# A change to a kernel

A Trainium2 kernel in raw Bass for eight cores. Each change is traced through the code before it is run; then its result is given, and at the end why.

## The inputs

From the reference program:

~~~python
kernel_name = 'mk_perceiver_d2_seqx_r2_b8dc39'
~~~

The reference program's inputs, by name, type and shape, before any split over the cores:

~~~text
x: float32 [4, 128, 512]
ctx_1024: float32 [4, 2048, 512]
mask_1_bf0: bool [1]
L0_xattn_W1: float32 [512, 512]
L0_xattn_b1: float32 [512]
L0_xattn_W2: float32 [512, 512]
L0_xattn_b2: float32 [512]
L0_xattn_W3: float32 [512, 512]
L0_attn_beta: float32 [16]
L0_attn_Wq: float32 [512, 512]
L0_attn_bq: float32 [512]
L0_attn_Wk: float32 [512, 512]
L0_attn_bk: float32 [512]
L0_attn_Wv: float32 [512, 512]
L0_attn_bv: float32 [512]
L0_attn_Wo: float32 [512, 512]
L0_attn_bo: float32 [512]
L0_ffn_Wg: float32 [8, 512]
L0_ffn_W1: float32 [8, 1024, 512]
L0_ffn_W2: float32 [8, 1024, 512]
L0_ffn_W3: float32 [8, 512, 1024]
L1_xattn_Wq: float32 [512, 512]
L1_xattn_Wk: float32 [512, 512]
L1_xattn_Wv: float32 [512, 512]
L1_xattn_Wo: float32 [512, 512]
L1_attn_W_qkv: float32 [3072, 512]
L1_attn_b_qkv: float32 [3072]
L1_attn_W_o: float32 [512, 1024]
L1_attn_b_o: float32 [512]
L1_ffn_w1: float32 [2048, 512]
L1_ffn_b1: float32 [2048]
L1_ffn_w2: float32 [512, 2048]
L1_ffn_b2: float32 [512]
~~~

## The kernel

This version passes the check below. Parts that the changes do not touch are left out, as marked.

~~~python
from contextlib import ExitStack
import concourse.bass as bass
from concourse import mybir
from concourse.alu_op_type import AluOpType as ALU
ACT = mybir.ActivationFunctionType
AX = mybir.AxisListType.X
F32 = mybir.dt.float32
F32R = mybir.dt.float32r
BF16 = mybir.dt.bfloat16
NCORES = 8
P = 128
D = 512
KC = D // P
NB = 4
OWN = NB - 1
SK = 2048
CH = 512
NCH = SK // CH
HC = CH // 2
NHC = SK // HC
# ... lines 21 to 35 left out
def build(nc, a, out, stages=LAST):
    ctx = ExitStack()
    with ctx:
        def sb(name, shape, dt=F32):
            return ctx.enter_context(nc.sbuf_tensor(name, shape, dt))
        def sem(name):
            return ctx.enter_context(nc.semaphore(name))
# ... lines 43 to 45 left out
        Y = sb("Y", [P, NB, D])
# ... lines 47 to 52 left out
        ident = sb("ident", [P, P])
        identb = sb("identb", [P, P], BF16)
        caus = sb("caus", [P, P])
        ones = sb("ones", [P, P])
# ... lines 57 to 62 left out
        bcol = sb("bcol", [P, 32])
        seen = sb("seen", [P, NB])
        side = sb("side", [P, 2])
        PS = ctx.enter_context(nc.psum_tensor("PS", [P, 8 * 512], F32))
        def bank(i, n=1):
            return PS[:, 512 * i:512 * (i + n)]
        def ar(kb, n):
            return AR[:, kb * KB:(kb + n) * KB]
        def tl(kb, n):
            return TL[:, kb * KB:(kb + n) * KB]
        def v3(ap, n):
            return ap.rearrange("p (a n) -> p a n", a=n)
        def rr(kb, n):
            return RR[:, kb * KB:(kb + n) * KB]
        def arr(kb, n):
            return ARR[:, (kb - 40) * KB:(kb - 40 + n) * KB]
        b1c, b2c = bcol[:, 0:4], bcol[:, 4:8]
        bqc, bkc = bcol[:, 8:16], bcol[:, 16:24]
        XT = v3(tl(0, 8), KC)
        BI = tl(8, 8)
        x_own, y_own = X[:, OWN, :], Y[:, OWN, :]
        own = slice(OWN, OWN + 1)
        a_ct = [ar(k, 8).rearrange("p (h k n) -> p h k n", h=2, k=KC) for k in (0, 8, 16, 96)]
        NRAW, NSPL, NFH = 3, 4, 6
        a_cn = [v3(x, 4) for x in (ar(24, 8), ar(32, 8), tl(0, 8))]
        a_nh = [v3(arr(k, 4), 2) for k in (48, 64, 104, 112)]
        a_nl = [v3(arr(k + 4, 4), 2) for k in (48, 64, 104, 112)]
        a_wa, a_wb = v3(ar(56, 8), KC), v3(ar(64, 8), KC)
        a_p = ar(72, 8)
# ... lines 92 to 105 stand in the diff
        a_ch = [v3(rr(16 + 8 * i, 4), KC) for i in range(NHR)]
        a_cl = [v3(rr(20 + 8 * i, 4), KC) for i in range(NHR)]
        a_qb = sb("a_qb", [P, NB])
        a_mx = sb("a_mx", [P, 2 * NB])
        a_m = sb("a_m", [P, NB])
        a_bias = sb("a_bias", [P, NB])
        a_rs = sb("a_rs", [P, 2 * NB])
        a_ri = sb("a_ri", [P, 2 * NB])
        b_w = [v3(ar(k, 8), KC) for k in (0, 8, 16, 96)]
        b_zf, b_s1, b_s2, b_s3 = ar(48, 10), ar(58, 10), ar(68, 10), ar(78, 10)
        b_z = v3(b_zf, NB + 1)
        b_pr = v3(b_s1[:, D:(NB + 1) * D], NB)
        b_beta = sb("b_beta", [P, 2 * H0])
# ... lines 119 to 217 left out
        x_landed = [sem(f"x_landed{i}") for i in range(2)]
# ... lines 219 to 222 left out
        ln_done = sem("ln_done")
        ln_turned = sem("ln_turned")
# ... lines 225 to 229 left out
        aw_landed = [sem(f"a_w{i}_landed") for i in range(2)]
        ab_landed = sem("a_b_landed")
        act_landed = [sem(f"a_ct{i}_landed") for i in range(4)]
        acn_landed = [sem(f"a_cn{i}_landed") for i in range(NRAW)]
        a_nhd = sem("a_cn_hi_done")
        a_nld = sem("a_cn_lo_done")
# ... lines 236 to 247 stand in the diff
        a_s = sem("a_s")
        a_nb = sem("a_nb")
# ... lines 250 to 345 left out
        block = ctx.enter_context(nc.Block())
        @block.sync
# ... lines 348 to 357 stand in the diff
                    sp.wait_ge(a_cld, 2 * (n - NCH + 1))
                sp.dma_start(a_ct[c], a["ctx_t"][n]).then_inc(act_landed[c], 16)
            def a_load_n(b, c):
                m = NCH * b + c
                if m >= NRAW:
                    ob, oc = divmod(m - NRAW, NCH)
                    if oc < NCH - 1:
                        sp.wait_ge(a_nld, NFH * ob + 2 * oc + 2)
# ... lines 366 to 372 stand in the diff
                a_load_n(0, c)
            for c in range(NCH):
                a_load_t(1, c)
            for b in range(NB):
# ... lines 377 to 381 left out
                a_load_n(b, 3)
                if b + 1 < NB:
# ... lines 384 to 390 stand in the diff
                    sp.dma_start(b_beta[:, 0:H0], a["beta"].partition_broadcast(P)).then_inc(bb_landed, 16)
                    sp.dma_start(seen[:, :], a["seen"]).then_inc(bb_landed, 16)
                    sp.dma_start(side[:, :], a["side"]).then_inc(bb_landed, 16)
                    sp.dma_start(c_wg[:, :, :], a["wgt"]).then_inc(cg_landed, 16)
            if stages >= 2:
                sp.wait_ge(a_cld, NHC * NB)
# ... lines 397 to 425 left out
            if stages >= 4:
# ... lines 427 to 433 left out
                sp.wait_ge(d_cld, NHC)
# ... lines 435 to 460 left out
        def _(pool):
            pool.memset(ident[:, :], 0.0).then_inc(const_step, 1)
            pool.memset(caus[:, :], 0.0).then_inc(const_step, 1)
            pool.memset(ones[:, :], 1.0).then_inc(const_ready, 1)
# ... lines 465 to 472 left out
            pool.tensor_copy(identb[:, :], ident[:, :]).then_inc(const_ready, 1)
# ... lines 474 to 493 left out
        def _(pe):
            def turn(n, ts):
                for t in ts:
                    pe.wait_ge(ln_done, NB * n + t + 1)
                    for c in range(KC):
                        last = pe.transpose(bank(c)[:, P * t:P * (t + 1)], Y[:, t, P * c:P * (c + 1)], ident[:, :])
                last.then_inc(ln_turned, 1)
            def turn_own(n, b):
                pe.wait_ge(ln_done, 2 * NB + n + 1)
                for c in range(KC):
                    last = pe.transpose(bank(b)[:, P * c:P * (c + 1)], y_own[:, P * c:P * (c + 1)], ident[:, :])
                last.then_inc(ln_turned, 1)
            def keep_clock(i, n):
                for _ in range(n):
                    pe.matmul(bank(i)[:, 0:P], ident[:, :], ident[:, :], start=True, stop=True)
            def gemm(dst, lhs, rhs, k):
                for i in range(k):
                    last = pe.matmul(dst, lhs(i), rhs(i), start=(i == 0), stop=(i == k - 1))
                return last
            def three(dst, k, lh, ll, rh, rl, split=None):
                for i in range(k):
                    if split is not None:
                        pe.wait_ge(a_lod, split + i + 1)
                    pe.matmul(dst, lh(i), rh(i), start=(i == 0), stop=False)
                    pe.matmul(dst, lh(i), rl(i), start=False, stop=False)
                    last = pe.matmul(dst, ll(i), rh(i), start=False, stop=(i == k - 1))
# ... lines 520 to 551 stand in the diff
                        three(bank(c)[:, HC * h:HC * (h + 1)], KC, lambda i: a_qh[:, i, tk], lambda i: a_ql[:, i, tk],
                              lambda i: a_ch[n % NHR][:, i, :], lambda i: a_cl[n % NHR][:, i, :]).then_inc(a_s, 1)
            def a_turn(b):
                for g in range(4):
# ... lines 556 to 558 left out
                    elif b and g == 0:
                        pe.wait_ge(a_phd, 4 * b)
                    elif b:
                        pe.wait_ge(a_pld, 3 * (b - 1) + g + 1)
                    for j in range(4):
                        last = pe.transpose(bank(ATB[g])[:, P * j:P * (j + 1)],
# ... lines 565 to 571 stand in the diff
                    pe.wait_ge(a_pld, 3 * b + j // 2 + 1)
                    pe.wait_ge(a_nld, NFH * b + j + 1)
# ... lines 574 to 581 left out
                pe.wait_ge(acn_landed[m % NRAW], 16 * (m // NRAW + 1))
                for i in range(4):
# ... lines 584 to 589 stand in the diff
                a_mix(b - 1)
                a_turn(b)
            def a_turn_out(ts):
                pe.wait_ge(a_o, ts[-1] + 1)
                for c in range(KC):
                    for t in ts:
                        last = pe.transpose(bank(c)[:, P * t:P * (t + 1)], a_ao[:, t, P * c:P * (c + 1)], ident[:, :])
                last.then_inc(o_turned, 1)
            def a_project(t, split=None):
                tk = slice(P * t, P * (t + 1))
                three(bank(AOB[t]), KC, lambda i: a_oh[:, i, tk], lambda i: a_ol[:, i, tk], lambda i: a_vh[:, i, :],
# ... lines 601 to 607 stand in the diff
            a_project(2)
            a_project(OWN, A_O + KC)
            if stages >= 2:
                turn(1, (0, 1))
            if stages >= 2:
                pe.wait_ge(xt_act, 1)
                for n, (m, t) in enumerate(B_ORDER):
                    if n == 2:
                        turn(1, (2, 3))
# ... lines 617 to 620 left out
                    gemm(bank(b_bank(m, t)), lambda i: XT[:, i, P * t:P * (t + 1)], lambda i: b_w[m][:, i, :], KC) \
# ... lines 622 to 635 left out
                gemm(bank(1), lambda i: XO[:, i, :], lambda i: b_w[3][:, i, :], KC).then_inc(proj_done, 1)
            if stages >= 3:
# ... lines 638 to 641 left out
                gemm(bank(6)[:, 0:NE], lambda i: XO[:, i, :], lambda i: c_wg[:, i, :], KC).then_inc(c_gate, 1)
# ... lines 643 to 679 left out
            if stages >= 4:
                c_out(NU - 2)
                def d_scores(i):
# ... lines 683 to 688 left out
                    for j in range(4):
                        rows = slice(DH0 * j, DH0 * (j + 1))
# ... lines 691 to 698 left out
                for n in range(NUN):
# ... lines 700 to 732 left out
                    if n == D_TOT and stages >= 5:
                        pe.wait_ge(d_uev, 8)
                        pe.wait_ge(q_abs, 2 * NA)
                        pe.matmul(bank(7)[:, 0:2 * NA], ones[:, :], q_sum[:, :], start=True, stop=True).then_inc(q_tot, 1)
# ... lines 737 to 742 left out
                def d_turned_scores(s):
# ... lines 744 to 759 left out
                    for k in range(4):
                        for j in range(4):
                            rows, keys = slice(DH0 * j, DH0 * (j + 1)), slice(CH * c + P * k, CH * c + P * (k + 1))
# ... lines 763 to 808 left out
            if stages >= 5:
# ... lines 810 to 822 left out
                for g in range(4):
                    for j in range(4):
                        h = e_head(g, j)
                        rows = slice(DH1 * (h % 2), DH1 * (h % 2) + DH1)
# ... lines 827 to 831 left out
                for f in range(2):
                    half = slice(D * f, D * (f + 1))
                    three(bank(5 + f), KC, lambda i: c_xh[:, i, :], lambda i: c_xl[:, i, :],
                          lambda i: e_vh[:, i, half], lambda i: e_vl[:, i, half]).then_inc(e_pj, 1)
# ... lines 836 to 875 left out
        def _(act):
            def copy(dst, src):
                return act.activation(dst, src, ACT.Copy)
            roots = [0]
            def take_root(t=own):
# ... lines 881 to 908 stand in the diff
                if n >= NHR:
                    act.wait_ge(a_s, n - NHR + 1)
                copy(a_ch[n % NHR], a_ct[c][:, n % 2, :, :]).then_inc(a_chd, 1)
# ... lines 912 to 914 left out
            def a_high_rows(n):
                m = NCH * (n // NFH) + n % NFH // 2
                act.wait_ge(acn_landed[m % NRAW], 16 * (m // NRAW + 1))
                if n >= NSPL:
# ... lines 919 to 935 stand in the diff
                    a_high(NHC * b + 5)
                    a_high_rows(NFH * (b - 1) + 0)
                    a_high(NHC * b + 6)
                    a_high_rows(NFH * (b - 1) + 1)
                    a_high(NHC * b + 7)
                    for j in range(2, NFH):
                        a_high_rows(NFH * (b - 1) + j)
                if b + 1 < NB:
# ... lines 944 to 950 stand in the diff
                if b:
                    act.wait_ge(a_t, 4 * b)
# ... lines 953 to 958 stand in the diff
                for g in range(4):
                    act.wait_ge(a_t, 4 * b + g + 1)
                    copy(a_ph[:, 4 * g:4 * g + 4, :] if g < 3 else a_pt, v3(bank(ATB[g]), 4)).then_inc(a_phd, 1)
            def a_high_out(n, ts):
                cols = slice(P * ts[0], P * (ts[-1] + 1))
                act.wait_ge(o_turned, n)
                for c in range(KC):
                    copy(a_oh[:, c, cols], bank(c)[:, cols]).then_inc(a_hid, 1)
# ... lines 967 to 973 left out
            if stages >= 2:
                take_root(slice(0, 2))
# ... lines 976 to 982 stand in the diff
                    cols = b_part(m)
                    act.wait_ge(b_zs, m + 1)
                    act.activation(b_s1[:, cols], b_zf[:, cols], ACT.Abs).then_inc(b_u, 1)
                    act.wait_ge(b_u, 2 * m + 1)
                    act.activation(b_s1[:, cols], b_s1[:, cols], ACT.Exp, scale=-1.0).then_inc(b_u, 1)
                    act.wait_ge(b_u, 2 * m + 2)
                    act.activation(b_s2[:, cols], b_s1[:, cols], ACT.Copy, bias=1.0).then_inc(b_w1p, 1)
                def b_log(m):
                    cols = b_part(m)
                    act.wait_ge(b_w1p, m + 1)
                    act.activation(b_s3[:, cols], b_s2[:, cols], ACT.Ln).then_inc(b_ln, 1)
# ... lines 994 to 996 left out
            if stages >= 3:
                def c_high(u):
# ... lines 999 to 1001 left out
                    copy(c_wh[u % NWS], c_w12[u % N12]).then_inc(c_hid, 1)
                def c_high_down(u):
# ... lines 1004 to 1006 left out
                    copy(c_3h[u % 2], c_w3[u % N3]).then_inc(c_3hd, 1)
                def c_high_gated(u):
# ... lines 1009 to 1011 left out
                    copy(c_gh[u % 2], v3(bank(2 + u % 2)[:, 0:HU], 2)).then_inc(c_ghd, 1)
                def d_high_weights(i):
                    act.wait_ge(w_landed[1 + i], W_D)
                    act.wait_ge(c_h, NU - 1 + i)
                    copy(d_wh[i], d_w[i]).then_inc(d_whd, 1)
                def d_high(n):
# ... lines 1018 to 1021 left out
                    copy(d_ch[n % 2], d_ct[c % 3][:, n % 2, :, :]).then_inc(d_chd, 1)
# ... lines 1023 to 1026 left out
                copy(c_xh, XO[:, :, :]).then_inc(c_xhd, 1)
# ... lines 1028 to 1048 left out
            if stages >= 4:
# ... lines 1050 to 1053 left out
                def d_shift(g):
                    act.wait_ge(d_mt, g + 1)
                    copy(d_mr[:, g, :], bank(7)[:, P * g:P * (g + 1)]).then_inc(d_mrd, 1)
                for n in range(NUN):
# ... lines 1058 to 1060 left out
                    if m:
                        copy(d_v[:, 2 * h + j, :], b).then_inc(d_uev, 1)
                    else:
                        copy(d_kt[:, 2 * j:2 * j + 2, HC * h:HC * (h + 1)], v3(b, 2)).then_inc(d_uev, 1)
# ... lines 1065 to 1069 left out
                    if n == NUN - 3:
                        copy(d_one, ones[:, :]).then_inc(d_oned, 1)
                    if n >= NUN - 2:
                        d_shift(n - NUN + 2)
                def d_weights(s):
# ... lines 1075 to 1078 left out
                    for half in range(2):
                        if half and s % NCH == 0 and s:
                            g = s // NCH - 1
                            act.wait_ge(d_mixed, 16 * (g + 1))
                            copy(d_xo[:, g, :], bank(6)[:, P * g:P * (g + 1)]).then_inc(d_ocd, 1)
                        act.activation(d_pt[s % NPT][:, 2 * half:2 * half + 2, :, :].rearrange("p j k n -> p (j k n)"),
                                       bank(d_pair(2 * s + half), 2), ACT.Exp, scale=float(DH0) ** -0.5).then_inc(d_exp, 1)
# ... lines 1086 to 1089 left out
            if stages >= 5:
                take_root()
                act.wait_ge(xo_done, 4)
                copy(c_xh, XO[:, :, :]).then_inc(c_xhd, 1)
                act.wait_ge(w_landed[2], W_E)
                for i in range(KC):
                    copy(e_vh[:, i, :], e_w[2][:, i, :]).then_inc(d_whd, 1)
# ... lines 1097 to 1101 left out
                copy(e_zt[:, 0:4, :], v3(bank(2), 4)).then_inc(e_zev, 1)
            if stages >= 6:
# ... lines 1104 to 1115 left out
                def f_take(f):
                    act.wait_ge(f_t, f + 1)
                    copy(f_ht[:, 4 * f:4 * f + 4, :], v3(bank(f).bitcast(BF16)[:, 0:D], 4)).then_inc(f_htd, 1)
# ... lines 1119 to 1124 left out
        def _(v):
# ... lines 1126 to 1143 left out
            def statistics(t):
                link(v.bn_stats(st[:, t, :], X[:, t, :]))
                link(v.bn_aggr(mv[:, t, :], st[:, t, :]))
            def layernorm(ts, rms=None):
                t = slice(ts[0], ts[-1] + 1)
                if rms is None:
                    root_of = v.tensor_scalar(rstd[:, t], mv[:, t, 1], 1e-5, 0.25, ALU.add, ALU.mult)
                else:
                    root_of = v.tensor_scalar(rstd[:, t], mv[:, t, 1], 0.25 * (1.0 + rms), 0.25 * rms * 1e-5,
                                              ALU.mult, ALU.add)
                inverse_root(root_of, t)
                for t in ts:
                    v.tensor_scalar(Y[:, t, :], X[:, t, :], mv[:, t, 0:1], rstd[:, t:t + 1],
                                    ALU.subtract, ALU.mult).then_inc(ln_done, 1)
            def take_own(turned, n, b):
                v.wait_ge(turned, n)
                v.tensor_copy(XO[:, :, :], v3(bank(b), KC)).then_inc(xo_done, 1)
            def add_own(n, b):
                v.wait_ge(proj_done, n)
                v.tensor_tensor(x_own, x_own, bank(b), ALU.add).then_inc(x_added, 1)
# ... lines 1164 to 1207 stand in the diff
                v.wait_ge(a_nhd, n + 1)
                v.tensor_tensor(a_nl[n % NSPL], a_cn[m % NRAW][:, 2 * (n % 2):2 * (n % 2) + 2, :],
                                a_nh[n % NSPL].bitcast(F32), ALU.subtract).then_inc(a_nld, 1)
            def a_take(b):
                link(v.tensor_tensor(a_ri[:, NB + b:NB + b + 1], a_rs[:, 2 * b:2 * b + 1],
                                     a_rs[:, 2 * b + 1:2 * b + 2], ALU.add))
                link(v.reciprocal(a_ri[:, b:b + 1], a_ri[:, NB + b:NB + b + 1]))
                v.wait_ge(a_pv, A_MIX * (b + 1))
                v.tensor_scalar(a_ao[:, b, :], bank(4), a_ri[:, b:b + 1], None, ALU.mult).then_inc(a_o, 1)
            def a_low_turned(b, g):
                ph = a_ph[:, 4 * g:4 * g + 4, :]
                v.wait_ge(a_phd, 4 * b + g + 1)
                v.tensor_tensor(a_pl[:, 4 * g:4 * g + 4, :], v3(bank(ATB[g]), 4), ph.bitcast(F32), ALU.subtract) \
                    .then_inc(a_pld, 1)
            for b in range(NB):
                if b:
                    a_low(NHC * b + 4)
                    a_low(NHC * b + 5)
                    a_low_rows(NFH * (b - 1) + 0)
                    a_low(NHC * b + 6)
                    a_low(NHC * b + 7)
                    for j in range(1, NSPL if b == OWN else NFH):
                        a_low_rows(NFH * (b - 1) + j)
                for f in range(2):
# ... lines 1232 to 1237 stand in the diff
                                ALU.subtract, ALU.mult).then_inc(a_nb, 1)
# ... lines 1239 to 1248 stand in the diff
                    a_take(OWN - 1)
                a_low_turned(b, 0)
                a_low_turned(b, 1)
                if b + 1 < NB:
                    a_low(NHC * (b + 1) + 2)
                a_low_turned(b, 2)
                if b + 1 < NB:
                    a_low(NHC * (b + 1) + 3)
# ... lines 1257 to 1259 left out
            def a_low_out(n, ts):
                cols = slice(P * ts[0], P * (ts[-1] + 1))
                for c in range(KC):
                    v.wait_ge(a_hid, A_O + n + c + 1)
                    v.tensor_tensor(a_ol[:, c, cols], bank(c)[:, cols], a_oh[:, c, cols].bitcast(F32), ALU.subtract) \
                        .then_inc(a_lod, 1)
            def a_add(t):
                v.wait_ge(proj_done, t + 1)
                v.tensor_tensor(X[:, t, :], X[:, t, :], bank(AOB[t]), ALU.add).then_inc(x_added, 1)
# ... lines 1269 to 1288 left out
            if stages >= 2:
                v.wait_ge(ln_done, 2 * NB)
                link(v.tensor_tensor(x_own, x_own, BI[:, 3 * D:4 * D], ALU.add))
                def b_add(i):
                    m, t = B_ORDER[i]
                    v.wait_ge(b_p, i + 1)
                    v.tensor_tensor(b_z[:, i, :], bank(b_bank(m, t)), BI[:, D * m:D * (m + 1)], ALU.add).then_inc(b_zq, 1)
                def b_scale(i, n):
# ... lines 1297 to 1299 left out
                    v.tensor_tensor(z4, z4, sc, ALU.mult).then_inc(b_zs, 1)
# ... lines 1301 to 1340 left out
                for t in range(NB):
                    v.wait_ge(b_p, NB + 1 + t + 1)
                    v.tensor_tensor(b_pr[:, t, :].rearrange("p (h d) -> p h d", h=H0),
                                    att[:, t, :].unsqueeze(2).broadcast_to([P, H0, DH0]),
                                    bank(b_bank(2, t)).rearrange("p (h d) -> p h d", h=H0), ALU.mult).then_inc(b_o, 1)
                def c_low(u):
                    v.wait_ge(c_hid, u + 1)
                    v.tensor_tensor(c_wl[u % NWS], c_w12[u % N12], c_wh[u % NWS].bitcast(F32), ALU.subtract) \
                        .then_inc(c_lod, 1)
                def c_low_down(u):
                    v.wait_ge(c_3hd, u + 1)
                    v.tensor_tensor(c_3l[u % 2], c_w3[u % N3], c_3h[u % 2].bitcast(F32), ALU.subtract).then_inc(c_3ld, 1)
                def c_low_gated(u):
                    v.wait_ge(c_ghd, u + 1)
                    v.tensor_tensor(c_gl[u % 2], v3(bank(2 + u % 2)[:, 0:HU], 2), c_gh[u % 2].bitcast(F32),
                                    ALU.subtract).then_inc(c_gtd, 1)
# ... lines 1357 to 1360 left out
                if stages >= 3:
                    c_low(1)
# ... lines 1363 to 1369 stand in the diff
                v.wait_ge(const_ready, N_CONST)
                gt, oh, g2, wt = c_k[:, 0, :], [c_k[:, 1, :], c_k[:, 2, :]], c_k[:, 3, :], c_k[:, 4, :]
                top = [c_s[:, 0:1], c_s[:, 1:2]]
                at = c_s[:, 2:3]
                link(v.tensor_copy(gt, bank(6)[:, 0:NE]))
                src = gt
                for i in range(2):
                    link(v.tensor_reduce(top[i], src, AX, ALU.max))
                    link(v.tensor_scalar(oh[i], src, top[i], None, ALU.is_equal))
                    link(v.tensor_tensor(oh[i], oh[i], rev8[:, :], ALU.mult))
                    link(v.tensor_reduce(at, oh[i], AX, ALU.max))
                    link(v.tensor_scalar(oh[i], oh[i], at, None, ALU.is_equal))
                    if i == 0:
                        link(v.scalar_tensor_tensor(g2, oh[0], NEG, gt, ALU.mult, ALU.add))
                        src = g2
                v.tensor_tensor(c_s[:, 3:4], top[1], top[0], ALU.subtract).then_inc(c_diff, 1)
# ... lines 1386 to 1390 left out
                def d_low_weights(i):
                    v.wait_ge(d_whd, i + 1)
                    v.tensor_tensor(d_wl[i], d_w[i], d_wh[i].bitcast(F32), ALU.subtract).then_inc(d_wld, 1)
                def d_low(n):
# ... lines 1395 to 1397 left out
                    v.tensor_tensor(d_cl[n % 2], d_ct[n // 2 % 3][:, n % 2, :, :], d_ch[n % 2].bitcast(F32),
                                    ALU.subtract).then_inc(d_cld, 1)
                for u in range(NU):
# ... lines 1401 to 1403 left out
                    v.tensor_tensor(c_g, c_sg, bank(u % 2)[:, HU:2 * HU], ALU.mult).then_inc(c_gd, 1)
# ... lines 1405 to 1424 left out
            if stages >= 4:
                statistics(OWN)
                layernorm([OWN])
                def q_means():
                    v.wait_ge(q_tot, 1)
                    link(v.tensor_reduce(wmean[:, :], bank(7)[:, 0:2 * NA].rearrange("p (i k) -> p i k", i=2), AX, ALU.add))
                    v.tensor_scalar(wmean[:, :], wmean[:, :], 1.0 / (D * FF), 1e-5, ALU.mult, ALU.max).then_inc(q_mean, 1)
# ... lines 1432 to 1434 left out
                def q_ternary(k):
# ... lines 1436 to 1440 left out
                    v.scalar_tensor_tensor(t, w, q_cut[:, 2 + i:3 + i], t, ALU.is_ge, ALU.add).then_inc(q_done, 1)
                def d_most(i):
# ... lines 1443 to 1450 left out
                    if c == NCH - 1:
                        heads = slice(4 * g, 4 * g + 4)
# ... lines 1453 to 1455 left out
                        v.wait_ge(d_nmd, g + 1)
                        v.tensor_copy(d_nx[:, g, :].rearrange("p (j n) -> p j n", j=4),
# ... lines 1458 to 1464 stand in the diff
                    if n in D_S:
                        d_most(D_S[n])
                    if n % 4 == 3 and n // 4 + 2 < NHC:
# ... lines 1468 to 1473 left out
                def d_partial(s):
# ... lines 1475 to 1478 left out
                    half = d_half[s % 2]
# ... lines 1480 to 1482 left out
                    v.tensor_tensor(d_ps[s % 2], half[:, :, 0, :], half[:, :, 1, :], ALU.add).then_inc(d_psd, 1)
                def d_divide(g):
                    cols = slice(P * g, P * (g + 1))
                    v.wait_ge(d_sumd, 16 * (g + 1))
                    v.reciprocal(d_inv[:, cols], bank(7)[:, cols]).then_inc(d_invd, 1)
# ... lines 1488 to 1492 left out
                    v.tensor_tensor(d_xo[:, g, :], d_xo[:, g, :] if g < KC - 1 else bank(6)[:, cols], d_inv[:, cols],
                                    ALU.mult).then_inc(d_o, 1)
# ... lines 1495 to 1500 left out
                d_divide(KC - 1)
# ... lines 1502 to 1508 stand in the diff
                    v.wait_ge(d_whd, 2 + i + 1)
                    v.tensor_tensor(e_vl[:, i, :], e_w[2][:, i, :], e_vh[:, i, :].bitcast(F32), ALU.subtract) \
                        .then_inc(d_wld, 1)
                v.wait_ge(eb_landed, 32)
                for m, (dst, bias, done) in enumerate(((e_qt, bqc, e_qd), (e_kt, bkc, e_kd))):
                    for f in range(2):
                        v.wait_ge(e_pj, 2 * m + f + 1)
                        v.tensor_tensor(dst[:, 4 * f:4 * f + 4, :], v3(bank(2 * m + f), 4),
                                        bias[:, 4 * f:4 * f + 4].unsqueeze(2).broadcast_to([P, 4, P]),
                                        ALU.add).then_inc(done, 1)
# ... lines 1519 to 1521 left out
                for g in range(4):
                    v.wait_ge(e_s, g + 1)
                    eg = e_e[:, 4 * g:4 * g + 4, :]
                    v.tensor_tensor(eg, v3(bank(SB[g]), 4), caus[:, :].unsqueeze(1).broadcast_to([P, 4, P]),
                                    ALU.add).then_inc(e_m, 1)
                    v.wait_ge(e_m, g + 1)
                    v.tensor_reduce(e_nm[:, 4 * g:4 * g + 4], eg, AX, ALU.max, negate=True).then_inc(e_mx, 1)
                for f in range(2):
                    half = slice(D * f, D * (f + 1))
# ... lines 1531 to 1536 left out
                    v.tensor_tensor(v4, v4, ri.unsqueeze(3).broadcast_to([P, 4, 2, DH1]), ALU.mult).then_inc(e_vs, 1)
                v.wait_ge(ln_done, 2 * NB + 3)
# ... lines 1539 to 1543 left out
            if stages >= 6:
                layernorm([OWN], rms=1e-5)
                v.wait_ge(ln_done, 2 * NB + 4)
# ... lines 1547 to 1555 left out
                v.tensor_scalar(f_yb, y_own, MAGIC, None, ALU.subtract).then_inc(f_ybd, 1)
# ... lines 1557 to 1567 left out
                for f in range(4):
                    part = slice(512 * f, 512 * (f + 1))
                    v.wait_ge(f_m1, f + 1)
                    v.scalar_tensor_tensor(f_h[:, part], bank(f), f_s[:, 5:6], f_b1[:, part],
                                           ALU.mult, ALU.add).then_inc(f_hd, 1)
# ... lines 1573 to 1581 left out
                v.tensor_scalar(f_s[:, 13:14], f_s[:, 11:12], 127.0, rstd[:, own], ALU.mult, ALU.mult).then_inc(f_scd, 1)
# ... lines 1583 to 1595 left out
                v.scalar_tensor_tensor(f_x, bank(4)[:, 0:DH], f_s[:, 12:13], f_x, ALU.mult, ALU.add).then_inc(x_added, 1)
def kernel(**inputs):
# ... lines 1598 to 1601 left out
    def rows(w):
        return w.reshape(-1, P, w.shape[1]).transpose(1, 0, 2)
    def columns(v):
        return v.reshape(-1, P).T
    qkv = a["L1_attn_W_qkv"].reshape(DQ, 3, D)
    bqkv = a["L1_attn_b_qkv"].reshape(DQ, 3)
    def up(name):
# ... lines 1609 to 1615 stand in the diff
        "l0a_w": np.stack([rows(a[f"L0_attn_W{n}"].T) for n in "qkvo"]),
        "l0a_bq": a["L0_attn_bq"], "l0a_bk": a["L0_attn_bk"], "l0a_bv": a["L0_attn_bv"], "l0a_bo": a["L0_attn_bo"],
        "wgt": rows(a["L0_ffn_Wg"].T),
        "moe_w12": np.concatenate([up("L0_ffn_W1"), up("L0_ffn_W2")], axis=3), "moe_w3": down,
        "l1x_w": np.stack([rows(a[f"L1_xattn_W{n}"].T) for n in "qkvo"]),
        "l1a_w": np.stack([rows(qkv[:, i].T) for i in range(3)]),
        "l1a_bv": bqkv[:, 2], "l1a_bo": a["L1_attn_b_o"], "l1a_wo": rows(a["L1_attn_W_o"].T),
        "w1t_f": rows(a["L1_ffn_w1"].T), "w2t_f": rows(a["L1_ffn_w2"].T),
# ... lines 1624 to 1649 left out
~~~

## The check

Each version is built for the chip and then run in the instruction-level simulator with its race detector on. The run must end, and the outputs must be finite and agree with the reference within bounds. A version can fail by a data race, a semaphore race, a deadlock, NaN or inf, wrong values, a read of memory that it has not written, or a refusal by the build. The simulator fills memory that was never written with NaN and refuses most reads of bytes that still belong to an earlier tile.

## Change 1, to the kernel above

~~~diff
--- before.py
+++ after.py
@@ -92,14 +92,13 @@
         a_ph, a_pl, a_pt = v3(arr(80, 6), 12), v3(arr(40, 6), 12), v3(ar(86, 2), 4)
         ATB = (5, 6, 7, 5)
         AOB = (5, 6, 7, 4)
-        a_qt, a_ao = v3(ar(88, 8), KC), v3(ar(88, 8), NB)
-        a_xh, a_xl = v3(rr(0, 8), KC), v3(rr(8, 8), KC)
-        a_qh, a_ql = a_xh, a_xl
-        a_th, a_tl = v3(rr(32, 8), KC), v3(rr(40, 8), KC)
-        a_wh = [[v3(rr(16 + 8 * m + 4 * i, 2), KC) for i in range(2)] for m in range(2)]
-        a_wl = [[v3(rr(18 + 8 * m + 4 * i, 2), KC) for i in range(2)] for m in range(2)]
-        def a_place(m, oc):
-            return 1 + oc + 2 * m + 2 * (oc >= 2)
+        a_ao = v3(ar(88, 8), NB)
+        a_w1h, a_w1l, a_w2h, a_w2l = [v3(rr(8 * i, 8), KC) for i in range(4)]
+        a_mh, a_ml = v3(arr(80, 8), KC), v3(arr(88, 8), KC)
+        a_xh, a_xl = v3(arr(104, 8), KC), v3(arr(112, 8), KC)
+        a_qh, a_ql = v3(rr(0, 8), KC), v3(rr(8, 8), KC)
+        a_prod = sb("a_prod", [P, KC])
+        a_w2b, a_w1b, a_bb = [sb(n, [P, w]) for n, w in (("a_w2b", KC), ("a_w1b", KC), ("a_bb", 1))]
         a_vh, a_vl = v3(rr(16, 8), KC), v3(rr(24, 8), KC)
         a_oh, a_ol = v3(rr(32, 8), KC), v3(rr(40, 8), KC)
         NHR = 4
@@ -236,12 +235,15 @@
         a_q = sem("a_q")
         a_whd = sem("a_wh_done")
         a_wld = sem("a_wl_done")
-        a_qev = sem("a_qev")
+        a_qev = sem("a_bias_products_taken")
         a_hid = sem("a_hi_done")
         a_lod = sem("a_lo_done")
-        A_X, A_T, A_Q, A_O = 0, KC, 2 * KC, 3 * KC
+        A_X = (KC, 2 * KC + 2)
+        A_Q = (KC + 2, 2 * KC + 4)
+        A_O = 3 * KC + 4
+        A_SPLIT = 4
         a_qpd = sem("a_qpd")
-        a_qbd = sem("a_qb_done")
+        a_qbd = sem("a_bias_products_done")
         a_qbe = sem("a_qb_taken")
         a_chd = sem("a_ch_done")
         a_cld = sem("a_cl_done")
@@ -348,10 +350,12 @@
         def _(sp):
             for i in range(2):
                 two = slice(2 * i, 2 * i + 2)
+                sp.dma_start(a_wa[:, two, :], a["w1n"][:, two, :]).then_inc(aw_landed[i], 16)
+                sp.dma_start(a_wb[:, two, :], a["w2n"][:, two, :]).then_inc(aw_landed[i], 16)
+            sp.dma_start(bcol[:, :], a["bcols"]).then_inc(ab_landed, 16)
+            for i in range(2):
+                two = slice(2 * i, 2 * i + 2)
                 sp.dma_start(X[:, two, :], a["x"][two].rearrange("b p d -> p b d")).then_inc(x_landed[i], 16)
-            sp.dma_start(a_wa, a["w1t"]).then_inc(aw_landed[0], 16)
-            sp.dma_start(bcol[:, :], a["bcols"]).then_inc(ab_landed, 16)
-            sp.dma_start(a_wb, a["w2n"]).then_inc(aw_landed[1], 16)
             def a_load_t(b, c):
                 n = NCH * b + c
                 if b:
@@ -366,7 +370,7 @@
                     else:
                         sp.wait_ge(a_pv, A_MIX * (ob + 1))
                 sp.dma_start(a_cn[m % NRAW], a["ctx_n"][m]).then_inc(acn_landed[m % NRAW], 16)
-            sp.wait_ge(aw_landed[1], 16)
+            sp.wait_ge(x_landed[0], 16)
             for c in range(NCH):
                 a_load_t(0, c)
             for c in range(NCH - 1):
@@ -384,7 +388,8 @@
                     a_load_n(b + 1, 0)
                     a_load_n(b + 1, 1)
                 if b == 1:
-                    sp.wait_ge(a_wld, a_place(0, KC - 1))
+                    sp.wait_ge(a_wld, A_SPLIT)
+                    sp.wait_ge(a_qbd, 2)
                     sp.dma_start(a_wa, a["w3t"]).then_inc(aw_landed[0], 16)
                     for i, name in enumerate(("l0a_bq", "l0a_bk", "l0a_bv", "l0a_bo")):
                         sp.dma_start(BI[:, D * i:D * (i + 1)], a[name].partition_broadcast(P)).then_inc(bb_landed, 16)
@@ -520,32 +525,64 @@
                 return last
             pe.wait_ge(const_ready, N_CONST)
             keep_clock(7, 20)
-            turn(0, (0, 1))
-            keep_clock(7, 10)
-            pe.wait_ge(ln_done, NB)
-            for c in range(KC):
-                for t in range(2, NB):
-                    last = pe.transpose(bank(c)[:, P * t:P * (t + 1)], Y[:, t, P * c:P * (c + 1)], ident[:, :])
-                last.then_inc(ln_turned, 1)
-            for oc in range(KC):
-                pe.wait_ge(a_wld, a_place(0, oc))
-                three(bank(4 + oc), KC, lambda i: a_wh[0][oc % 2][:, i, :], lambda i: a_wl[0][oc % 2][:, i, :],
-                      lambda i: a_xh[:, i, :], lambda i: a_xl[:, i, :], A_X if oc == 0 else None).then_inc(a_q, 1)
-            for oc in range(KC):
-                pe.wait_ge(a_wld, a_place(1, oc))
-                three(bank(oc), KC, lambda i: a_wh[1][oc % 2][:, i, :], lambda i: a_wl[1][oc % 2][:, i, :],
-                      lambda i: a_th[:, i, :], lambda i: a_tl[:, i, :], A_T if oc == 0 else None).then_inc(a_qpd, 1)
+            def a_product(half):
+                pe.wait_ge(a_wld, 2 * half + 2)
+                for xb in range(KC):
+                    rows = slice(P * xb, P * (xb + 1))
+                    for i in (2 * half, 2 * half + 1):
+                        pe.matmul(bank(4 + xb), a_w1h[:, i, rows], a_w2h[:, i, :], start=(i == 0), stop=False)
+                        pe.matmul(bank(4 + xb), a_w1h[:, i, rows], a_w2l[:, i, :], start=False, stop=False)
+                        last = pe.matmul(bank(4 + xb), a_w1l[:, i, rows], a_w2h[:, i, :], start=False,
+                                         stop=(i == KC - 1))
+                    if half:
+                        last.then_inc(a_q, 1)
+            def a_bias(b, w, col):
+                for c in range(KC):
+                    last = gemm(bank(b)[:, c:c + 1], lambda i: w[:, i, P * c:P * (c + 1)], lambda i: col[:, i:i + 1], KC)
+                return last
+            def a_turn_x(half):
+                pe.wait_ge(ln_done, 2 * half + 2)
+                for p in range(2):
+                    for c in (2 * p, 2 * p + 1):
+                        for t in range(2):
+                            at = 2 * P * (c % 2) + P * t
+                            last = pe.transpose(bank(2 * half + p)[:, at:at + P],
+                                                Y[:, 2 * half + t, P * c:P * (c + 1)], ident[:, :])
+                    last.then_inc(ln_turned, 1)
+            def q_at(half, cb):
+                return bank(4 + cb)[:, 0:2 * P] if half == 0 else bank(6 + cb // 2)[:, 2 * P * (cb % 2):2 * P * (cb % 2 + 1)]
+            def a_queries(half):
+                tk = slice(2 * P * half, 2 * P * (half + 1))
+                pe.wait_ge(a_lod, A_X[half] + 2)
+                for cb in range(KC):
+                    cols = slice(P * cb, P * (cb + 1))
+                    three(q_at(half, cb), KC, lambda i: a_mh[:, i, cols], lambda i: a_ml[:, i, cols],
+                          lambda i: a_xh[:, i, tk], lambda i: a_xl[:, i, tk]).then_inc(a_qpd, 1)
+            def a_query_bias(t):
+                for i in range(KC):
+                    for k, x in enumerate((a_xh, a_xl)):
+                        last = pe.matmul(bank(4)[:, t:t + 1], x[:, i, P * t:P * (t + 1)].bitcast(F32), a_w1b[:, i:i + 1],
+                                         start=(i == 0 and k == 0), stop=(i == KC - 1 and k == 1))
+                return last
+            a_product(0)
             pe.wait_ge(ab_landed, 16)
-            for t in range(NB):
-                last = gemm(bank(4)[:, t:t + 1], lambda i: a_qt[:, i, P * t:P * (t + 1)],
-                            lambda i: b2c[:, i:i + 1], KC)
-            last.then_inc(a_qbd, 1)
-            pe.wait_ge(a_lod, A_Q + KC)
+            a_bias(2, a_wb, b1c).then_inc(a_qbd, 1)
+            a_product(1)
+            a_turn_x(0)
+            a_bias(3, a_wa, b2c)
+            pe.wait_ge(a_qev, 1)
+            gemm(bank(3)[:, KC:KC + 1], lambda i: ones[:, :], lambda i: a_prod[:, i:i + 1], KC).then_inc(a_qbd, 1)
+            a_queries(0)
+            pe.wait_ge(a_qev, 3)
+            a_turn_x(1)
+            pe.wait_ge(a_lod, A_Q[0] + KC)
             def a_scores(b):
                 tk = slice(P * b, P * (b + 1))
                 for c in range(NCH):
                     if b:
                         pe.wait_ge(a_exp, 2 * (b - 1) + 1 + c // 2)
+                    elif c == 2:
+                        pe.wait_ge(a_lod, A_X[1] + 2)
                     for h in range(2):
                         n = NHC * b + 2 * c + h
                         pe.wait_ge(a_cld, n + 1)
@@ -565,7 +602,7 @@
                                             a_p[:, CH * g + P * j:CH * g + P * (j + 1)], ident[:, :])
                     last.then_inc(a_t, 1)
             def a_mix(b):
-                pe.wait_ge(a_qbe, 1)
+                pe.wait_ge(a_qbe, 2)
                 if b:
                     pe.wait_ge(a_o, b)
                 for j in range(NFH):
@@ -584,6 +621,13 @@
                     last = pe.matmul(bank(4), a_pt[:, i, :], a_cn[m % NRAW][:, i, :], start=False, stop=(i == 3))
                 last.then_inc(a_pv, 1)
             a_scores(0)
+            a_query_bias(0).then_inc(a_qbd, 1)
+            a_queries(1)
+            pe.wait_ge(a_qbe, 1)
+            for t in range(1, NB):
+                last = a_query_bias(t)
+            last.then_inc(a_qbd, 1)
+            pe.wait_ge(a_lod, A_Q[1] + KC)
             a_turn(0)
             for b in range(1, NB):
                 a_scores(b)
@@ -601,7 +645,7 @@
                       lambda i: a_vl[:, i, :], split).then_inc(proj_done, 1)
             a_turn_out(range(OWN))
             a_mix(OWN)
-            pe.wait_ge(a_wld, 2 * KC + 1)
+            pe.wait_ge(a_wld, A_SPLIT + 1)
             a_project(0, A_O)
             a_project(1)
             a_turn_out([OWN])
@@ -881,28 +925,33 @@
                 roots[0] += 1
                 act.wait_ge(root_asked, roots[0])
                 act.activation(root[:, t], rstd[:, t], ACT.Sqrt).then_inc(root_done, 1)
+            for half in range(2):
+                two = slice(2 * half, 2 * half + 2)
+                act.wait_ge(aw_landed[half], 32)
+                copy(a_w1h[:, two, :], a_wa[:, two, :]).then_inc(a_whd, 1)
+                copy(a_w2h[:, two, :], a_wb[:, two, :]).then_inc(a_whd, 1)
             take_root(slice(0, 2))
+            for xb in range(KC):
+                act.wait_ge(a_q, xb + 1)
+                copy(a_mh[:, xb, :], bank(4 + xb)).then_inc(a_hid, 1)
+            def a_high_x(half):
+                tk = slice(2 * P * half, 2 * P * (half + 1))
+                for p in range(2):
+                    act.wait_ge(ln_turned, 2 * half + p + 1)
+                    copy(a_xh[:, 2 * p:2 * p + 2, tk], v3(bank(2 * half + p), 2)).then_inc(a_hid, 1)
+            def a_high_queries(half):
+                tk = slice(2 * P * half, 2 * P * (half + 1))
+                act.wait_ge(a_qev, 2)
+                for cb in range(KC):
+                    if half == 0:
+                        act.wait_ge(a_qpd, cb + 1)
+                        src = bank(4 + cb)[:, 0:2 * P]
+                    else:
+                        act.wait_ge(a_qpd, KC + 2 * (cb // 2) + 2)
+                        src = bank(6 + cb // 2)[:, 2 * P * (cb % 2):2 * P * (cb % 2 + 1)]
+                    act.activation(a_qh[:, cb, tk], src, ACT.Identity, bias=a_w2b[:, cb:cb + 1]).then_inc(a_hid, 1)
+            a_high_x(0)
             take_root(slice(2, NB))
-            def a_high_weights(m, oc):
-                act.wait_ge(aw_landed[m], 16)
-                if oc >= 2:
-                    act.wait_ge(a_qpd if m else a_q, oc - 1)
-                copy(a_wh[m][oc % 2], (a_wa, a_wb)[m][:, :, P * oc:P * (oc + 1)]).then_inc(a_whd, 1)
-            a_high_weights(0, 0)
-            a_high_weights(0, 1)
-            for c in range(KC):
-                act.wait_ge(ln_turned, c + 2)
-                copy(a_xh[:, c, :], bank(c)).then_inc(a_hid, 1)
-            a_high_weights(1, 0)
-            a_high_weights(1, 1)
-            act.wait_ge(ab_landed, 16)
-            for oc in range(KC):
-                act.wait_ge(a_q, oc + 1)
-                act.activation(a_qt[:, oc, :], bank(4 + oc), ACT.Identity, bias=b1c[:, oc:oc + 1]).then_inc(a_qev, 1)
-                act.wait_ge(a_qev, oc + 1)
-                copy(a_th[:, oc, :], a_qt[:, oc, :]).then_inc(a_hid, 1)
-                if oc < 2:
-                    a_high_weights(0, oc + 2)
             def a_high(n):
                 c = n // 2 % NCH
                 act.wait_ge(act_landed[c], 16 * (n // NHC + 1))
@@ -919,17 +968,11 @@
                     act.wait_ge(a_pv, a_eaten(n - NSPL))
                 copy(a_nh[n % NSPL], a_cn[m % NRAW][:, 2 * (n % 2):2 * (n % 2) + 2, :]).then_inc(a_nhd, 1)
             a_high(0)
-            for oc in range(KC):
-                act.wait_ge(a_qpd, oc + 1)
-                copy(a_qh[:, oc, :], bank(oc)).then_inc(a_hid, 1)
-                if oc < 2:
-                    a_high_weights(1, oc + 2)
+            a_high_queries(0)
             a_high(1)
-            for n in range(2, NHR):
+            a_high_x(1)
+            for n in range(2, NHC):
                 a_high(n)
-            for n in range(NHR, NHC):
-                a_high(n)
-            act.wait_ge(a_wld, 2 * KC)
             for b in range(NB):
                 if b:
                     a_high(NHC * b + 4)
@@ -944,7 +987,7 @@
                     for n in range(NHR):
                         a_high(NHC * (b + 1) + n)
                 if b == OWN:
-                    act.wait_ge(aw_landed[0], 32)
+                    act.wait_ge(aw_landed[0], 48)
                     act.wait_ge(a_s, NHC * NB)
                     copy(a_vh, a_wa).then_inc(a_whd, 1)
                 act.wait_ge(a_nb, b + 1)
@@ -953,6 +996,10 @@
                 for f in range(2):
                     act.activation(a_p[:, 1024 * f:1024 * (f + 1)], bank(2 * f, 2), ACT.Exp, bias=a_bias[:, b:b + 1],
                                    scale=1.0 / 32, accum_out=a_rs[:, 2 * b + f:2 * b + f + 1]).then_inc(a_exp, 1)
+                if b == 0:
+                    a_high_queries(1)
+                    act.wait_ge(a_wld, A_SPLIT)
+                    act.wait_ge(a_qbd, 4)
                 if b == OWN:
                     for j in range(NSPL):
                         a_high_rows(NFH * OWN + j)
@@ -976,7 +1023,7 @@
                 for i in range(2):
                     if i:
                         take_root(slice(2, 4))
-                    act.wait_ge(ln_turned, KC + 2 + i)
+                    act.wait_ge(ln_turned, KC + 1 + i)
                     half = slice(2 * P * i, 2 * P * (i + 1))
                     copy(XT[:, :, half], v3(bank(0, 4), KC)[:, :, half]).then_inc(xt_act, 1)
                 def b_exp(m):
@@ -1164,44 +1211,53 @@
                 v.wait_ge(x_added, n)
                 statistics(OWN)
             everything = list(range(NB))
-            for i in range(2):
-                v.wait_ge(x_landed[i], 16)
-                statistics(2 * i)
-                statistics(2 * i + 1)
-                layernorm(everything[2 * i:2 * i + 2])
-            def a_low_weights(m, oc):
-                v.wait_ge(a_whd, a_place(m, oc))
-                v.tensor_tensor(a_wl[m][oc % 2], (a_wa, a_wb)[m][:, :, P * oc:P * (oc + 1)],
-                                a_wh[m][oc % 2].bitcast(F32), ALU.subtract).then_inc(a_wld, 1)
-            a_low_weights(0, 0)
-            for c in range(KC):
-                v.wait_ge(a_hid, A_X + c + 1)
-                v.tensor_tensor(a_xl[:, c, :], bank(c), a_xh[:, c, :].bitcast(F32), ALU.subtract).then_inc(a_lod, 1)
-            a_low_weights(0, 1)
-            a_low_weights(1, 0)
-            a_low_weights(1, 1)
-            for oc in range(KC):
-                v.wait_ge(a_hid, A_T + oc + 1)
-                v.tensor_tensor(a_tl[:, oc, :], a_qt[:, oc, :], a_th[:, oc, :].bitcast(F32), ALU.subtract) \
-                    .then_inc(a_lod, 1)
-                if oc < 2:
-                    a_low_weights(0, oc + 2)
+            for half in range(2):
+                two = slice(2 * half, 2 * half + 2)
+                for m, (raw, hi, lo) in enumerate(((a_wa, a_w1h, a_w1l), (a_wb, a_w2h, a_w2l))):
+                    v.wait_ge(a_whd, 2 * half + m + 1)
+                    v.tensor_tensor(lo[:, two, :], raw[:, two, :], hi[:, two, :].bitcast(F32), ALU.subtract) \
+                        .then_inc(a_wld, 1)
+            v.wait_ge(ab_landed, 16)
+            v.tensor_tensor(a_prod[:, :], b1c, b2c, ALU.mult).then_inc(a_qev, 1)
+            def a_normal(half):
+                v.wait_ge(x_landed[half], 16)
+                statistics(2 * half)
+                statistics(2 * half + 1)
+                layernorm(everything[2 * half:2 * half + 2])
+            def a_low_x(half):
+                tk = slice(2 * P * half, 2 * P * (half + 1))
+                for p in range(2):
+                    v.wait_ge(a_hid, A_X[half] + p + 1)
+                    v.tensor_tensor(a_xl[:, 2 * p:2 * p + 2, tk], v3(bank(2 * half + p), 2),
+                                    a_xh[:, 2 * p:2 * p + 2, tk].bitcast(F32), ALU.subtract).then_inc(a_lod, 1)
+            def a_low_queries(half):
+                tk = slice(2 * P * half, 2 * P * (half + 1))
+                for cb in range(KC):
+                    src = bank(4 + cb)[:, 0:2 * P] if half == 0 else \
+                        bank(6 + cb // 2)[:, 2 * P * (cb % 2):2 * P * (cb % 2 + 1)]
+                    v.wait_ge(a_hid, A_Q[half] + (2 * (cb // 2) + 2 if half else cb + 1))
+                    v.scalar_tensor_tensor(a_ql[:, cb, tk], src, a_w2b[:, cb:cb + 1], a_qh[:, cb, tk].bitcast(F32),
+                                           ALU.add, ALU.subtract).then_inc(a_lod, 1)
+            a_normal(0)
+            v.wait_ge(a_qbd, 1)
+            v.tensor_copy(a_w2b[:, :], bank(2)[:, 0:KC]).then_inc(a_qev, 1)
+            for xb in range(KC):
+                v.wait_ge(a_hid, xb + 1)
+                v.tensor_tensor(a_ml[:, xb, :], bank(4 + xb), a_mh[:, xb, :].bitcast(F32), ALU.subtract).then_inc(a_lod, 1)
+            a_low_x(0)
+            v.wait_ge(a_qbd, 2)
+            v.tensor_copy(a_bb[:, :], bank(3)[:, KC:KC + 1])
+            v.tensor_copy(a_w1b[:, :], bank(3)[:, 0:KC]).then_inc(a_qev, 1)
+            a_normal(1)
             def a_low(n):
                 v.wait_ge(a_chd, n + 1)
                 v.tensor_tensor(a_cl[n % NHR], a_ct[n // 2 % NCH][:, n % 2, :, :], a_ch[n % NHR].bitcast(F32),
                                 ALU.subtract).then_inc(a_cld, 1)
+            a_low_queries(0)
             a_low(0)
-            for oc in range(KC):
-                v.wait_ge(a_hid, A_Q + oc + 1)
-                v.tensor_tensor(a_ql[:, oc, :], bank(oc), a_qh[:, oc, :].bitcast(F32), ALU.subtract).then_inc(a_lod, 1)
-                if oc < 2:
-                    a_low_weights(1, oc + 2)
-            for n in range(1, NHR):
-                a_low(n)
-            v.wait_ge(a_qbd, 1)
-            v.tensor_copy(a_qb[:, :], bank(4)[:, 0:NB]).then_inc(a_qbe, 1)
-            v.wait_ge(a_qbe, 1)
-            for n in range(NHR, NHC):
+            a_low(1)
+            a_low_x(1)
+            for n in range(2, NHC):
                 a_low(n)
             def a_low_rows(n):
                 m = NCH * (n // NFH) + n % NFH // 2
@@ -1232,6 +1288,11 @@
                     v.wait_ge(a_s, NHC * b + 4 * f + 4)
                     last = v.tensor_reduce(a_mx[:, 2 * b + f:2 * b + f + 1], bank(2 * f, 2), AX, ALU.max)
                 link(last)
+                if b == 0:
+                    v.wait_ge(a_qbd, 3)
+                    v.wait_ge(a_qev, 3)
+                    v.tensor_tensor(a_qb[:, 0:1], bank(4)[:, 0:1], a_bb[:, :], ALU.add).then_inc(a_qbe, 1)
+                    v.wait_ge(a_qbe, 1)
                 link(v.tensor_scalar(a_m[:, b:b + 1], a_mx[:, 2 * b:2 * b + 1], a_mx[:, 2 * b + 1:2 * b + 2],
                                      a_qb[:, b:b + 1], ALU.max, ALU.add))
                 v.tensor_scalar(a_bias[:, b:b + 1], a_m[:, b:b + 1], a_qb[:, b:b + 1], -1.0 / 32,
@@ -1239,10 +1300,15 @@
                 if b + 1 < NB:
                     a_low(NHC * (b + 1))
                     a_low(NHC * (b + 1) + 1)
+                    if b == 0:
+                        a_low_queries(1)
+                        v.wait_ge(a_qbd, 4)
+                        v.tensor_scalar(a_qb[:, 1:NB], bank(4)[:, 1:NB], a_bb[:, :], None, ALU.add).then_inc(a_qbe, 1)
+                        v.wait_ge(a_qbe, 2)
                 else:
                     for j in range(NSPL, NFH):
                         a_low_rows(NFH * (b - 1) + j)
-                    v.wait_ge(a_whd, 2 * KC + 1)
+                    v.wait_ge(a_whd, A_SPLIT + 1)
                     v.tensor_tensor(a_vl, a_wa, a_vh.bitcast(F32), ALU.subtract).then_inc(a_wld, 1)
                     for j in range(NSPL):
                         a_low_rows(NFH * OWN + j)
@@ -1363,7 +1429,7 @@
                 add_own(X_B, 1)
             if stages >= 3:
                 layernorm([OWN])
-                take_own(ln_turned, KC + 4, 7)
+                take_own(ln_turned, KC + 3, 7)
                 v.wait_ge(c_xhd, 1)
                 v.tensor_tensor(c_xl, XO[:, :, :], c_xh.bitcast(F32), ALU.subtract).then_inc(c_xld, 1)
                 v.wait_ge(c_gate, 1)
@@ -1458,7 +1524,7 @@
                                       d_nm[:, heads].unsqueeze(2).broadcast_to([P, 4, DH0])).then_inc(d_nxd, 1)
                 for n in range(NUN):
                     if n == 7:
-                        take_own(ln_turned, KC + 5, 5)
+                        take_own(ln_turned, KC + 4, 5)
                     if n == D_Q:
                         v.wait_ge(d_q, 1)
                         v.tensor_copy(d_qt, bank(4)).then_inc(d_qtd, 1)
@@ -1502,7 +1568,7 @@
                 add_own(X_D, 2)
             if stages >= 5:
                 layernorm([OWN], rms=1.1920929e-07)
-                take_own(ln_turned, KC + 6, 4)
+                take_own(ln_turned, KC + 5, 4)
                 v.wait_ge(c_xhd, 2)
                 v.tensor_tensor(c_xl, XO[:, :, :], c_xh.bitcast(F32), ALU.subtract).then_inc(c_xld, 1)
                 def e_low_values(i):
@@ -1609,7 +1675,7 @@
         return a[name].reshape(NU, HU, KC, P).transpose(0, 3, 2, 1)
     down = a["L0_ffn_W3"].reshape(NE, D, UE, HU // P, P).transpose(0, 2, 4, 3, 1).reshape(NU, P, HU // P, D)
     shared = {
-        "w1t": rows(a["L0_xattn_W1"].T), "w2n": rows(a["L0_xattn_W2"]), "w3t": rows(a["L0_xattn_W3"].T),
+        "w1n": rows(a["L0_xattn_W1"]), "w2n": rows(a["L0_xattn_W2"]), "w3t": rows(a["L0_xattn_W3"].T),
         "bcols": np.concatenate([columns(a["L0_xattn_b1"]), columns(a["L0_xattn_b2"]), columns(bqkv[:, 0]),
                                  columns(bqkv[:, 1]), np.zeros((P, 8), np.float32)], axis=1),
         "beta": a["L0_attn_beta"],
~~~

### Trace

1. The diff in order.
- Buffers: `a_w1h..a_w2l` take rr 0-32, `a_mh/a_ml` arr 80-96, `a_xh/a_xl` arr 104-120, `a_qh/a_ql` rr 0-16. New small tiles are `a_prod`, `a_w2b`, `a_w1b`, `a_bb`.
- Constants: `A_X=(4,10)`, `A_Q=(6,12)`, `A_O=16`, `A_SPLIT=4`.
- SP: weights load in halves (two DMAs per `aw_landed[i]`), then bcol, then X. The reload of `a_wa` waits `a_wld` 4 and `a_qbd` 2.
- PE: products go to banks 4-7, bias products to banks 2 and 3, turns to banks 0-3, queries to banks 4-7 and then 6-7, query bias to bank 4.
- ACT and V: matching splits and bias evacuations. `ln_turned` constants drop by one. The host swaps `w1t` for `w1n`.

2. Counts on `a_hid`. ACT gives 4 (`a_mh`), 2 (`a_high_x(0)`), 4 (queries 0), 2 (`a_high_x(1)`), 4 (queries 1), so the running totals are 4, 6, 10, 12, 16. These equal `A_X[0]`, `A_Q[0]`, `A_X[1]`, `A_Q[1]`, `A_O`. V's `a_lod` has the same order and totals. `ln_turned` reaches 4 where it was 5, so KC+1+i, KC+3, KC+4 and KC+5 agree.

3. Are the query operands and banks safe? `a_queries(0)` waits `a_lod` 6, after V has read banks 4-7 for `a_ml` and banks 0-1 for `a_xl`. ACT reads bank 4+cb at `a_qpd` cb+1, V only after the matching `a_hid`. In half 1, two groups share bank 6; ACT waits `KC + 2*(cb//2) + 2`, that is 6 then 8, and V waits `a_hid` 14 then 16. No engine reads a bank another is reading or writing, so the pairing closes the collision question.

4. `a_turn_x(1)` overwrites banks 2 and 3. PE waits `a_qev` 3, and V's increments are prod 1, `a_w2b` 2, `a_w1b` 3. The `a_bb` copy from bank 3 carries no increment but precedes the third on VectorE, a strict FIFO queue. `a_scores(0)` writes banks 0-1 after `a_lod` 10, and banks 2-3 after `a_lod` 12 (`elif c == 2`). Closed.

5. Overlays. `a_high(0)` writes rr 16-20 over `a_w2h`; ACT has by then met `a_q` 4, after all products. `a_qh` on rr 0-8 is also written after `a_q` 4. `a_ph` on arr 80-86 is written after `a_t` 1, and PE issues `a_turn(0)` after `a_queries(1)`. `a_nh[2]` and `a_nh[3]` cover `a_xh/a_xl`; ACT waits `a_qbd` 4, which follows the last query-bias matmul. `a_nh[1]` covers `a_wb`, and the same wait covers its bias reads. Each overlay has a wait.

6. Bank 4 in block 0. `a_query_bias(0)` writes column 0 after `a_lod` 10. V adds `a_bb` at `a_qbd` 3 and raises `a_qbe` to 1; PE then writes columns 1-3 and raises `a_qbd` to 4; V evacuates and raises `a_qbe` to 2. `a_mix` waits 2. Each `start` clears bits only, so finished columns keep their data, as the Trainium skill's PSUM page states.

7. Deadlock? V runs its weight splits, prod, normal 0, `a_qbd` 1, `a_ml`, `a_low_x(0)`, `a_qbd` 2, normal 1. ACT's second `take_root` comes after `a_high_x(0)`, which needs only PE's `a_turn_x(0)` and `ln_done` 2. Later, V's `a_low(1)` needs ACT's `a_high(1)`, after queries 0, and `a_low_x(1)` needs `a_turn_x(1)`, which PE issues before scores. In block 0 the maximum waits scores, then `a_query_bias(0)`, neither of which waits on it. No cycle appears.

8. Values and operands. The product sums W1[o,x]·W2[o,c]; `a_w2b` is W2ᵀb1; `a_w1b` is W1ᵀb2; `a_bb` is b1·b2. The split query adds `a_w2b` on both paths. `scalar_tensor_tensor` has one PSUM tensor, one SBUF tensor and a pointer scalar, which is legal. The query-bias matmul uses F32 on both sides through `bitcast(F32)`.

9. Now the weight loads against their raw readers. SP issues `a_wa[0:2]`, `a_wb[0:2]` on `aw_landed[0]` and `a_wa[2:4]`, `a_wb[2:4]` on `aw_landed[1]`. ACT waits 32 on each, and the full sum of two DMAs is sound. V's `a_wld` is 1, 2 for half 0 and 3, 4 for half 1.

PE runs `a_product(0)`, whose wait is `pe.wait_ge(a_wld, 2 * half + 2)` = 2. Then come `pe.wait_ge(ab_landed, 16)` and `a_bias(2, a_wb, b1c)`. Its gemm reads `w[:, i, P * c:P * (c + 1)]` for i = 0, 1, 2, 3 with k = KC = 4.

Indices 0 and 1 are covered by `a_wld` 2. Who orders i = 2 and 3, written by the DMA on `aw_landed[1]`? The `a_wld` 4 wait is in `a_product(1)`, after this gemm. `const_ready` concerns constants. `ab_landed` counts only the bcol DMA.

10. Does the later bcol DMA imply the earlier weights? Both span 128 partitions on one SP row, so k would be 16, and the Trainium skill's DMA page says the semaphore write lands after earlier writes of that engine. That would cover the bytes on the chip by way of engine assignment. The same page says completion is not FIFO per issuing engine, and that the ordering an author has is the first DMA's own completion semaphore. In semaphores, `a_wb[:, 2:4]` write and PE read have no edge. The other raw reader, `a_bias(3, a_wa, b2c)`, follows `a_product(1)` and its `a_wld` 4, so it closes.

11. Weighing. Counts, banks, overlays and values hold. The exposed place is the first bias product, which reads all of `a_wb` while only its first half is waited for. It stands on every schedule as an unordered pair, early in the kernel. Only a detector crediting queue-order completion through bcol would let it pass. The likely first report is a data race on `a_wb` between the second-half DMA and PE.

Verdict before the run: it fails with a data race (chance of passing: 31 in 100).

### Result

The version passed the check.

## Why change 1 passed

A near version failed with a data race:

~~~text
PsumBankConflict: PSUM bank conflict (core 0): DVE READ(PS) and the earlier Activation READ(PS) both use PSUM bank 6, partitions 0-31, and nothing orders them: the earlier instruction is Activation instruction #34 and engine DVE is only synchronized with Activation instructions through #33.
Prior Instruction I-4228 : ACT Activation wait:S[a_qpd]>=6 out=[dt.float32r@RR_set+768:[[12288, 128], [1, 256]]] in=[dt.float32@PS_set+3328:[[4096, 128], [1, 256]], dt.float32@a_w2b_set+1:[[4, 128], [1, 1]], 1, 0] func=ActivationFunctionType.Identity  update:S[a_hi_done]++1
[cut]
~~~

From that version to this one:

~~~diff
--- before.py
+++ after.py
@@ -1236,5 +1236,5 @@
                     src = bank(4 + cb)[:, 0:2 * P] if half == 0 else \
                         bank(6 + cb // 2)[:, 2 * P * (cb % 2):2 * P * (cb % 2 + 1)]
-                    v.wait_ge(a_hid, A_Q[half] + cb + 1)
+                    v.wait_ge(a_hid, A_Q[half] + (2 * (cb // 2) + 2 if half else cb + 1))
                     v.scalar_tensor_tensor(a_ql[:, cb, tk], src, a_w2b[:, cb:cb + 1], a_qh[:, cb, tk].bitcast(F32),
                                            ALU.add, ALU.subtract).then_inc(a_lod, 1)
~~~

The place where the change could most easily break is bank 6 in `a_low_queries(1)`. In half 1, `q_at` puts two groups in one bank: cb 0 and 1 in bank 6, cb 2 and 3 in bank 7. ScalarE and VectorE both read them. The PSUM page of the Trainium skill decides the case: two engines on one bank and quadrant collide, read against read included, even at different columns.

The line that holds is `v.wait_ge(a_hid, A_Q[half] + (2 * (cb // 2) + 2 if half else cb + 1))`. With `A_Q[1]` = 12 it waits for 14, then 16, so ScalarE has finished both reads of a bank before VectorE starts there. Half 0 has one bank per cb, so `cb + 1` is enough.

The near version waited for 13 at cb 0. The message's ScalarE instruction reads `PS_set+3328`, which is 6·512+256, the cb 1 slice of bank 6, with bias `a_w2b_set+1`. Its update brings `a_hid` to 14. VectorE was synchronized only through the ScalarE instruction before it, so its pair is likely the cb 0 subtraction.

The PE side is held by ScalarE's wait `KC + 2 * (cb // 2) + 2`, which is 6, then 8: both groups of a bank are complete before either is read.

On a chip. No chip run of this version is shown, and a pass in the simulator leaves that open.

The trace in hindsight. Step 3 closed the real risk correctly; steps 10 and 11 went wrong. Step 10 named the argument that orders `a_bias(2, a_wb, b1c)` after the second `a_wb` load, then set it aside because completion is not FIFO per issuing engine. The DMA page's counterexample is a later DMA with k = 1.

Here SP issues both weight halves before bcol. Both tiles have 128 partitions outermost, and the host builds `bcols` with 128 rows, so k is 16 for all of them. Each engine's semaphore write lands after that engine's earlier writes, so `ab_landed` at 16 covers the weights by that page. The page still advises waiting on the first DMA's own semaphore. That the detector credits this order is inferred from the pass.

Step 4 stands: VectorE's queue is strict FIFO, so the `a_bb` copy reads bank 3 ahead of the copy that raises `a_qev` to 3, and the pass shows no report there. The stale read that the VectorE page describes is between two consecutive ops with no semaphore between them; here `v.wait_ge(a_qev, 3)` stands between the `a_bb` copy and its use, and the increment it waits for is on a later VectorE copy.

To carry over. When a change packs two matmul groups into one PSUM bank that two engines then read, check that the second engine waits for the first engine's last read of the whole bank. Before calling a DMA unordered behind the semaphore of a later one on the same queue, work out k for both: with k = 16 each, the skill page's strongly ordered write covers the earlier data.
